# A change to a kernel

A Trainium2 kernel in Tile for eight cores. Each change is traced through the code before it is run; then its result is given, and at the end why.

## The inputs

From the reference program:

~~~python
kernel_name = 'mk_macaron_d1_jaxref_r8_adf06d'
~~~

The reference program's inputs, by name, type and shape, before any split over the cores:

~~~text
L0_attn_x: bfloat16 [4, 512, 256]
L0_attn_wq: bfloat16 [2048, 256]
L0_attn_wk: bfloat16 [512, 256]
L0_attn_wv: bfloat16 [512, 256]
L0_attn_wo: bfloat16 [256, 2048]
L0_attn_key_weights: bfloat16 [16]
L0_ffn_router_w: bfloat16 [256, 8]
L0_ffn_router_b: bfloat16 [8]
L0_ffn_expert_w: bfloat16 [8, 256, 256]
L0_ffn_expert_b: bfloat16 [8, 256]
L0_ffn_proj_w: bfloat16 [256, 256]
L0_ffn_proj_b: bfloat16 [256]
L0_ffn_norm_w: bfloat16 [256]
~~~

## The kernel

This version passes the check below.

~~~python
import numpy as np
import ml_dtypes
from concourse import mybir, bass
from concourse.libnrt import PhysicalAddress, get_dma_mask_from_physical, logical_to_physical_core_id
from concourse.kernels.custom_comms.operand import DstId, remote_transfer
ALL = ("core_a", "core_b", "hbm")
BF = mybir.dt.bfloat16
F32 = mybir.dt.float32
U32 = mybir.dt.uint32
ACT = mybir.ActivationFunctionType
ALU = mybir.AluOpType
PE, POOL, SP = mybir.EngineType.PE, mybir.EngineType.Pool, mybir.EngineType.SP
S, D, E, HD, NH = 512, 256, 8, 128, 16
SCALE = HD ** -0.5
def input_shard_spec():
    return {
        "L0_attn_x": (("core_a", "core_b"), None, None),
        "L0_attn_wq": (ALL, None),
        "L0_attn_wk": (("core_a", "core_b"), "hbm"),
        "L0_attn_wv": (("core_a", "core_b"), "hbm"),
        "L0_attn_wo": (None, ALL),
        "L0_attn_key_weights": (ALL,),
    }
def _tables():
    half = HD // 2
    inv = 1.0 / 10000.0 ** (np.arange(half, dtype=np.float32) / half)
    t = np.zeros((2, 128, 640), np.float32)
    for p in range(2):
        tok = np.concatenate([128 * j + 64 * p + np.arange(64) for j in range(4)]).astype(np.float32)
        ang = inv[:, None] * tok[None, :]
        c, s = np.cos(ang), np.sin(ang)
        t[p, :64, 0:256] = c
        t[p, 64:, 0:256] = c
        t[p, :64, 256:512] = s
        t[p, 64:, 256:512] = -s
        tri = (np.arange(64)[:, None] <= np.arange(64)[None, :]).astype(np.float32)
        oth = np.full((64, 64), float(p), np.float32)
        t[p, :64, 512:576], t[p, 64:, 512:576] = tri, oth
        t[p, :64, 576:640], t[p, 64:, 576:640] = oth, tri
    return t.astype(ml_dtypes.bfloat16)
def _consts():
    c = np.zeros((128, 136), np.float32)
    c[:, :128] = np.eye(128)
    c[:, 128:] = np.arange(8)[None, :]
    return c.astype(ml_dtypes.bfloat16)
def _phys(lg, node):
    return logical_to_physical_core_id(lg, node, trn_type="TRN2")
NARMS = 128 if [_phys(i, 0) for i in range(128)] == [_phys(i, 1) for i in range(128)] else 512
def kernel(tc, ins, outs):
    nc = tc.nc
    x, out = ins["L0_attn_x"], outs[0]
    V, A, G, T, SY = nc.vector, nc.scalar, nc.gpsimd, nc.tensor, nc.sync
    tabs = nc.inline_tensor(_tables(), name="ropemask")
    cons = nc.inline_tensor(_consts(), name="consts")
    import contextlib
    with contextlib.ExitStack() as st:
        cp = st.enter_context(tc.sbuf_pool(name="const", bufs=1))
        wp = st.enter_context(tc.sbuf_pool(name="work", bufs=2))
        pp = st.enter_context(tc.psum_pool(name="ps", bufs=1))
        def sb(shape, dt, name):
            return cp.tile(shape, dt, name=name)
        def ps(tag, bufs, dt=F32, n=512):
            return pp.tile([128, n], dt, name=tag, tag=tag, bufs=bufs)
        pid = SY.partition_id()
        par = SY.snap(pid & 1)
        wqn = sb([128, 2, 256], BF, "wqn")
        wkvn = sb([128, 256], BF, "wkvn")
        won = sb([128, 2, 256], BF, "won")
        kwb = sb([128, 2], BF, "kwb")
        con = sb([128, 136], BF, "con")
        xin = sb([128, 2, 256], BF, "xin")
        ew = sb([128, 2, 8, 256], BF, "ew")
        pw = sb([128, 2, 256], BF, "pw")
        rw = sb([128, 2, 8], BF, "rw")
        nw = sb([128, 256], BF, "nw")
        tab = sb([128, 640], BF, "tab")
        ident = con[:, 0:128]
        iota = con[:, 128:136]
        warm = sb([128, 512], BF, "warm")
        V.memset(warm[:], 0.0)
        brow = sb([128, 2312], BF, "brow")
        V.memset(brow[:, 0:2048], 0.0)
        V.memset(brow[:, 2048:2312], 0.0)
        ones = sb([128, 128], BF, "ones")
        V.memset(ones[:], 1.0)
        eb, pb, rb = brow[:, 0:2048], brow[:, 2048:2304], brow[:, 2304:2312]
        mhalf = sb([128, 1], F32, "mhalf")
        V.memset(mhalf[:], -0.5)
        xv = x[0].rearrange("(q j s i) d -> s q j i d", q=2, j=2, s=2)
        ewv = ins["L0_ffn_expert_w"].rearrange("e (h k) f -> k h e f", k=128)
        for q in range(2):
            SY.dma_start(out=xin[:, q, :], in_=xv[bass.ds(par, 1), q].rearrange("o j i d -> (o j) i d"))
        A.dma_start(out=con[:], in_=cons[:, :])
        for u in range(2):
            for ih in range(2):
                (A if u == 0 else SY).dma_start(out=ew[:, ih, 4 * u:4 * u + 4, :], in_=ewv[:, ih, 4 * u:4 * u + 4, :])
        G.dma_start(out=rw[:], in_=ins["L0_ffn_router_w"].rearrange("(h k) e -> k h e", k=128))
        G.dma_start(out=eb[0:1, :], in_=ins["L0_ffn_expert_b"][:, :].rearrange("e f -> (e f)").unsqueeze(0))
        G.dma_start(out=rb[0:1, :], in_=ins["L0_ffn_router_b"][:].unsqueeze(0))
        G.dma_start(out=pb[0:1, :], in_=ins["L0_ffn_proj_b"][:].unsqueeze(0))
        A.dma_start(out=wqn[:], in_=ins["L0_attn_wq"].rearrange("(h p) i -> p h i", p=128))
        A.dma_start(out=kwb[:], in_=ins["L0_attn_key_weights"][:].partition_broadcast(128))
        SY.dma_start(out=pw[:], in_=ins["L0_ffn_proj_w"].rearrange("(h k) f -> k h f", k=128))
        A.dma_start(out=wkvn[:, 0:128], in_=ins["L0_attn_wk"][:, :])
        SY.dma_start(out=wkvn[:, 128:256], in_=ins["L0_attn_wv"][:, :])
        A.dma_start(out=won[:], in_=ins["L0_attn_wo"].rearrange("(h p) i -> p h i", p=128))
        SY.dma_start(out=nw[:], in_=ins["L0_ffn_norm_w"][:].partition_broadcast(128))
        SY.dma_start(out=tab[:], in_=tabs[bass.ds(par, 1), :, :].rearrange("o p f -> (o p) f"))
        nwh = sb([128, 256], BF, "nwh")
        V.tensor_scalar(out=nwh[:], in0=nw[:], scalar1=0.5, scalar2=None, op0=ALU.mult)
        pwarm = ps("v", 2)
        for _ in range(10):
            T.matmul(pwarm[:], lhsT=warm[:, 0:128], rhs=warm[:], start=True, stop=True)
        wmine = sb([128, 1280], BF, "wmine")
        wall = sb([128, 8, 1280], BF, "wall")
        KK = sb([128, 2, 2, 2, 64, 4], BF, "KK")
        VV = sb([128, 2, 2, 4, 129], BF, "VV")
        fin = sb([128, 2, 2, 4, 256], BF, "fin")
        fs = sb([128, 2, 256], BF, "fs")
        V.memset(VV[:, :, :, :, 128:129], 1.0)
        def layernorm(xa, xnT, q, tag):
            stt = wp.tile([128, 6], F32, name="st" + tag, tag="st")
            V.bn_stats(stt[:], xa)
            mv = wp.tile([128, 2], F32, name="mv" + tag, tag="mv")
            V.bn_aggr(mv[:], stt[:])
            ve = wp.tile([128, 1], F32, name="ve" + tag, tag="ve")
            V.tensor_scalar(out=ve[:], in0=mv[:, 1:2], scalar1=1e-5, scalar2=None, op0=ALU.add)
            rs = wp.tile([128, 1], F32, name="rs" + tag, tag="rs")
            G.tensor_tensor(out=rs[:], in0=ve[:], in1=mhalf[:], op=ALU.pow)
            xn = wp.tile([128, 256], BF, name="xn" + tag, tag="xn")
            V.tensor_scalar(out=xn[:], in0=xa, scalar1=mv[:, 0:1], scalar2=rs[:], op0=ALU.subtract, op1=ALU.mult)
            pt = ps("t", 1, BF, 1024)
            for ih in range(2):
                T.transpose(pt[:, ih * 128:ih * 128 + 128], xn[:, ih * 128:ih * 128 + 128], ident)
            V.tensor_copy(xnT[:, :, q * 128:q * 128 + 128], pt[:, 0:256].rearrange("p (h t) -> p h t", h=2))
        def ffn(xa, q, xo, tag):
            xnT = wp.tile([128, 2, 128], BF, name="xT" + tag, tag="xT")
            layernorm(xa, xnT, 0, tag)
            py = ps("y", 1)
            pl = py[:, 256:264]
            for ih in range(2):
                T.matmul(pl, lhsT=xnT[:, ih, :], rhs=rw[:, ih, :], start=ih == 0, stop=False)
            T.matmul(pl, lhsT=ones[:], rhs=rb[:], start=False, stop=True)
            Ss = wp.tile([128, 8, 256], BF, name="S" + tag, tag="S")
            for u in range(4):
                ph = ps("b", 3)
                T.matmul(ph[:], lhsT=ones[:], rhs=eb[:, 512 * u:512 * u + 512], start=True, stop=False)
                for ih in range(2):
                    T.matmul(ph[:], lhsT=xnT[:, ih, :], rhs=ew[:, ih, 2 * u:2 * u + 2, :], start=False, stop=ih == 1)
                A.activation(out=Ss[:, 2 * u:2 * u + 2, :], in_=ph[:].rearrange("p (e f) -> p e f", e=2), func=ACT.Silu)
            lg = wp.tile([128, 8], F32, name="lg" + tag, tag="lg")
            V.tensor_copy(lg[:], pl)
            mx = wp.tile([128, 8], F32, name="mx" + tag, tag="mx")
            V.max(out=mx[:], in_=lg[:])
            mi = wp.tile([128, 8], U32, name="mi" + tag, tag="mi")
            V.max_index(out=mi[:], in_max=mx[:], in_values=lg[:])
            mf = wp.tile([128, 2], F32, name="mf" + tag, tag="mf")
            V.tensor_copy(mf[:], mi[:, 0:2])
            df = wp.tile([128, 1], F32, name="df" + tag, tag="df")
            V.tensor_tensor(out=df[:], in0=mx[:, 0:1], in1=mx[:, 1:2], op=ALU.subtract)
            th = wp.tile([128, 1], F32, name="th" + tag, tag="th")
            A.activation(out=th[:], in_=df[:], func=ACT.Tanh, scale=0.5)
            w2 = wp.tile([128, 2], F32, name="w2" + tag, tag="w2")
            V.tensor_scalar(out=w2[:, 0:1], in0=th[:], scalar1=0.5, scalar2=0.5, op0=ALU.mult, op1=ALU.add)
            V.tensor_scalar(out=w2[:, 1:2], in0=th[:], scalar1=-0.5, scalar2=0.5, op0=ALU.mult, op1=ALU.add)
            wa = wp.tile([128, 2, 8], F32, name="wa" + tag, tag="wa")
            for k in range(2):
                V.tensor_scalar(out=wa[:, k, :], in0=iota, scalar1=mf[:, k:k + 1], scalar2=w2[:, k:k + 1],
                                op0=ALU.is_equal, op1=ALU.mult)
            we = wp.tile([128, 8], BF, name="we" + tag, tag="we")
            V.tensor_tensor(out=we[:], in0=wa[:, 0, :], in1=wa[:, 1, :], op=ALU.add)
            Dg = wp.tile([128, 8, 128], BF, name="D" + tag, tag="D")
            V.tensor_tensor(out=Dg[:], in0=ident.unsqueeze(1).to_broadcast([128, 8, 128]),
                            in1=we[:].unsqueeze(2).to_broadcast([128, 8, 128]), op=ALU.mult)
            T.matmul(py[:, 0:256], lhsT=ones[:], rhs=pb[:], start=True, stop=False)
            for ih in range(2):
                T.matmul(py[:, ih * 128:ih * 128 + 128], lhsT=xnT[:, ih, :], rhs=ident, start=False, stop=False)
            pc = ps("b", 3)
            for fh in range(2):
                for e in range(8):
                    T.matmul(pc[:, fh * 128:fh * 128 + 128], lhsT=Ss[:, e, fh * 128:fh * 128 + 128], rhs=Dg[:, e, :],
                             start=e == 0, stop=e == 7)
            cT = wp.tile([128, 256], BF, name="cT" + tag, tag="cT")
            V.tensor_copy(cT[:], pc[:, 0:256])
            for fh in range(2):
                T.matmul(py[:, 0:256], lhsT=cT[:, fh * 128:fh * 128 + 128], rhs=pw[:, fh, :], start=False, stop=fh == 1)
            sq = wp.tile([128, 256], F32, name="sq" + tag, tag="sq")
            ss = wp.tile([128, 1], F32, name="ss" + tag, tag="ss")
            A.activation(out=sq[:], in_=py[:, 0:256], func=ACT.Square, accum_out=ss[:])
            ms = wp.tile([128, 1], F32, name="ms" + tag, tag="ms")
            V.tensor_scalar(out=ms[:], in0=ss[:], scalar1=1.0 / 256, scalar2=1e-6, op0=ALU.mult, op1=ALU.add)
            rr = wp.tile([128, 1], F32, name="rr" + tag, tag="rr")
            G.tensor_tensor(out=rr[:], in0=ms[:], in1=mhalf[:], op=ALU.pow)
            yn = wp.tile([128, 256], F32, name="yn" + tag, tag="yn")
            V.scalar_tensor_tensor(out=yn[:], in0=py[:, 0:256], scalar=rr[:], in1=nwh[:], op0=ALU.mult, op1=ALU.mult)
            V.tensor_tensor(out=xo, in0=yn[:], in1=xa, op=ALU.add)
        wqs = sb([128, 2, 256], BF, "wqs")
        for h in range(2):
            V.tensor_scalar(out=wqs[:, h, :], in0=wqn[:, h, :], scalar1=kwb[:, h:h + 1], scalar2=None, op0=ALU.mult)
        pt = ps("t", 1, BF, 1024)
        for ih in range(2):
            for h in range(2):
                T.transpose(pt[:, ih * 256 + h * 128:ih * 256 + h * 128 + 128], wqs[:, h, ih * 128:ih * 128 + 128], ident)
            T.transpose(pt[:, 512 + ih * 128:640 + ih * 128], wkvn[:, ih * 128:ih * 128 + 128], ident)
        V.tensor_copy(wmine[:, 0:768], pt[:, 0:768])
        pt = ps("t", 1, BF, 1024)
        for hh in range(2):
            for oh in range(2):
                T.transpose(pt[:, hh * 256 + oh * 128:hh * 256 + oh * 128 + 128], won[:, oh, hh * 128:hh * 128 + 128], ident)
        V.tensor_copy(wmine[:, 768:1280], pt[:, 0:512])
        cc = st.enter_context(tc.collective(replica_groups=[list(range(8))],
                                            shared_outs=[wall[:], KK[:], VV[:], fin[:]], sems=5))
        s_w, s_k0, s_k1, s_f0, s_f1 = cc.sems
        s_kv = (s_k0, s_k1)
        inc = cc.remote_dma_broadcast_einops(wall[:], wmine[:], remote_sem=s_w, repeat="R p f -> S p R f")
        cc.wait_inc(s_w, inc, acquire=[wall[:]])
        x1 = sb([128, 2, 256], F32, "x1")
        xT2 = sb([128, 2, 256], BF, "xT2")
        for q in range(2):
            ffn(xin[:, q, :], q, x1[:, q, :], "a%d" % q)
        def rope(dst, src, n, q, tag, off):
            ta = wp.tile([128, 8, 128], BF, name="ra" + tag, tag="ra")
            tb = wp.tile([128, 8, 128], BF, name="rb" + tag, tag="rb")
            C = tab[:, q * 128:q * 128 + 128].unsqueeze(1).to_broadcast([128, n, 128])
            for lo, hi, E in ((0, 64, V), (64, 0, off)):
                Sn = tab[hi:hi + 64, 256 + q * 128:384 + q * 128].unsqueeze(1).to_broadcast([64, n, 128])
                E.tensor_tensor(out=tb[lo:lo + 64, 0:n, :], in0=src[hi:hi + 64], in1=Sn, op=ALU.mult)
            V.tensor_tensor(out=ta[:, 0:n, :], in0=src, in1=C, op=ALU.mult)
            for d, ix in dst:
                V.tensor_tensor(out=d, in0=ix(ta), in1=ix(tb), op=ALU.add)
        def par_ix(e):
            return lambda t: t[:, 0:4].rearrange("p g (e i) -> p e g i", e=2)[:, e]
        def kv(q):
            layernorm(x1[:, q, :], xT2, q, "b%d" % q)
            kr = wp.tile([128, 4, 128], BF, name="kr%d" % q, tag="kr")
            pk = ps("b", 3)
            for g in range(4):
                for ih in range(2):
                    T.matmul(pk[:, g * 128:g * 128 + 128], lhsT=wall[:, 2 * g + ih, 512:640],
                             rhs=xT2[:, ih, q * 128:q * 128 + 128], start=ih == 0, stop=ih == 1)
            A.copy(out=kr[:], in_=pk[:].rearrange("p (g t) -> p g t", g=4))
            rope([(KK[:, q, e, e].rearrange("p i g -> p g i"), par_ix(e)) for e in range(2)], kr[:], 4, q, "k%d" % q, V)
            pv = ps("b", 3)
            for ih in range(2):
                T.matmul(pv[:], lhsT=xT2[:, ih, q * 128:q * 128 + 128],
                         rhs=wall[:].rearrange("p (g h) c -> p h g c", h=2)[:, ih, :, 640:768], start=ih == 0, stop=ih == 1)
            for e in range(2):
                A.copy(out=VV[64 * e:64 * e + 64, q, e, :, 0:128],
                       in_=pv[64 * e:64 * e + 64, :].rearrange("p (g d) -> p g d", g=4))
            for arm in tc.SwitchCoreId([POOL], n=NARMS):
                me, pp_ = arm.pa.phys, _phys(arm.logical ^ 1, arm.node_id_4 & 1)
                pa = PhysicalAddress.from_phys(pp_)
                full = get_dma_mask_from_physical(me, pp_)
                engs = [e for e in range(16) if full >> e & 1]
                parts = [sum(1 << e for e in engs[i::4]) for i in range(4)]
                tr = [(KK[:, q, 0, 0], KK[:, q, 0, 1]), (KK[:, q, 1, 1], KK[:, q, 1, 0]),
                      (VV[0:64, q, 0], VV[64:128, q, 0]), (VV[64:128, q, 1], VV[0:64, q, 1])]
                cc.remote_dma_fused([
                    remote_transfer(dst_ids=[DstId(rid=pa.rid, pnc=pa.pnc)], dma_engine_mask=m, remote_sem=s_kv[q].sem, src=a, dst=b)
                    for m, (a, b) in zip(parts, tr)])
            cc.wait_inc(s_kv[q], 16, acquire=[KK[:, q], VV[:, q]])
        Qs = [sb([128, 16, 128], BF, "Q%d" % q) for q in range(2)]
        def qproj(q):
            for g2 in range(2):
                qr = wp.tile([128, 8, 128], BF, name="qr", tag="qr")
                for gg in range(2):
                    pq = ps("b", 3)
                    for k in range(4):
                        h = 8 * g2 + 4 * gg + k
                        for ih in range(2):
                            T.matmul(pq[:, k * 128:k * 128 + 128],
                                     lhsT=wall[:, h // 2, ih * 256 + (h % 2) * 128:ih * 256 + (h % 2) * 128 + 128],
                                     rhs=xT2[:, ih, q * 128:q * 128 + 128], start=ih == 0, stop=ih == 1)
                    A.copy(out=qr[:, 4 * gg:4 * gg + 4, :], in_=pq[:].rearrange("p (g t) -> p g t", g=4))
                rope([(Qs[q][:, 8 * g2:8 * g2 + 8, :], lambda t: t[:])], qr[:], 8, q, "q%d%d" % (q, g2), G)
        PTs = [[sb([128, 2 + 2 * q, 4, 128], BF, "PT%d%d" % (q, i)) for i in range(2)] for q in range(2)]
        for q in range(2):
            for t in PTs[q]:
                V.memset(t[:, 2 * q + 1, :, 0:64], 0.0)
        x2 = sb([128, 2, 256], F32, "x2")
        def attn(q):
            nj = 2 + 2 * q
            po = ps("o", 1)
            for g in range(4):
                PT = PTs[q][g % 2]
                for j in range(nj):
                    c0 = 64 if j == nj - 1 else 0
                    w = 128 - c0
                    pS = ps("b", 3)
                    T.matmul(pS[:, 0:4 * w], lhsT=KK[:, j // 2, j % 2, :, :, g].rearrange("p s i -> p (s i)"),
                             rhs=Qs[q][:, 4 * g:4 * g + 4, c0:128], start=True, stop=True)
                    A.activation(out=PT[:, j, :, c0:128], in_=pS[:, 0:4 * w].rearrange("p (h t) -> p h t", h=4),
                                 func=ACT.Exp, scale=SCALE)
                    if j >= 2 * q:
                        m = tab[:, 512 + 64 * (j % 2):576 + 64 * (j % 2)].unsqueeze(1).to_broadcast([128, 4, 64])
                        V.tensor_tensor(out=PT[:, j, :, c0:c0 + 64], in0=PT[:, j, :, c0:c0 + 64], in1=m, op=ALU.mult)
                On = wp.tile([128, 4, 128], BF, name="On", tag="On")
                for h2 in range(2):
                    pv = ps("v", 2)
                    for k in range(2):
                        h = 2 * h2 + k
                        for j in range(nj):
                            T.matmul(pv[:, k * 129:k * 129 + 129], lhsT=PT[:, j, h, :],
                                     rhs=VV[:, j // 2, j % 2, g, :], start=j == 0, stop=j == nj - 1)
                    pvv = pv[:, 0:258].rearrange("p (h d) -> p h d", h=2)
                    rc = wp.tile([128, 2], F32, name="rc", tag="rc")
                    V.reciprocal(rc[:], pvv[:, :, 128])
                    V.tensor_tensor(out=On[:, 2 * h2:2 * h2 + 2, :], in0=pvv[:, :, 0:128],
                                    in1=rc[:].unsqueeze(2).to_broadcast([128, 2, 128]), op=ALU.mult)
                pt = ps("t", 1, BF, 1024)
                for h in range(4):
                    T.transpose(pt[:, h * 128:h * 128 + 128], On[:, h, :], ident)
                OT = wp.tile([128, 4, 128], BF, name="OT", tag="OT")
                A.copy(out=OT[:], in_=pt[:, 0:512].rearrange("p (h t) -> p h t", h=4))
                for h in range(4):
                    hg = 4 * g + h
                    T.matmul(po[:, 0:256], lhsT=OT[:, h, :],
                             rhs=wall[:, hg // 2, 768 + (hg % 2) * 256:1024 + (hg % 2) * 256],
                             start=hg == 0, stop=hg == 15)
            V.tensor_tensor(out=x2[:, q, :], in0=po[:, 0:256], in1=x1[:, q, :], op=ALU.add)
        def ffn2(q):
            ffn(x2[:, q, :], q, fs[:, q, :], "c%d" % q)
            for arm in tc.SwitchCoreId([POOL], n=NARMS):
                rank = arm.logical % 8
                node = arm.node_id_4 & 1
                me, p0 = arm.pa.phys, _phys(arm.logical - rank, node)
                pa = PhysicalAddress.from_phys(p0)
                full = get_dma_mask_from_physical(me, p0)
                engs = [e for e in range(16) if full >> e & 1]
                r64 = 64 * (rank & 1)
                cc.remote_dma_fused([remote_transfer(
                    dst_ids=[DstId(rid=pa.rid, pnc=pa.pnc)], dma_engine_mask=sum(1 << e for e in engs[s::2]),
                    remote_sem=(s_f0, s_f1)[q].sem, src=fs[64 * s:64 * s + 64, q, :],
                    dst=fin[r64:r64 + 64, q, s, rank // 2, :]) for s in range(2)])
        kv(0)
        qproj(0)
        kv(1)
        attn(0)
        qproj(1)
        ffn2(0)
        attn(1)
        ffn2(1)
        ov = out.rearrange("b (j p) d -> j p b d", p=128)
        for arm in tc.SwitchCoreId([POOL, SP], n=NARMS):
            if arm.logical % 8:
                continue
            node = arm.node_id_4 & 1
            tot = sum(bin(get_dma_mask_from_physical(_phys(arm.logical + r, node), arm.pa.phys)).count("1") for r in range(8))
            for q in range(2):
                cc.wait_inc((s_f0, s_f1)[q], tot, acquire=[fin[:, q]])
                for s in range(2):
                    SY.dma_start(out=ov[2 * q + s], in_=fin[:, q, s])
~~~

## The check

Each version is built for the chip and then run in the instruction-level simulator with its race detector on. The run must end, and the outputs must be finite and agree with the reference within bounds. A version can fail by a data race, a semaphore race, a deadlock, NaN or inf, wrong values, a read of memory that it has not written, or a refusal by the build. The simulator fills memory that was never written with NaN and refuses most reads of bytes that still belong to an earlier tile. Tile gives a tile its slot at its first write; tiles of one tag take their slots in the order in which the code first writes them, while other ready work may be reordered; a deadlock over slots is found when the kernel is built.

## Change 1, to the kernel above

~~~diff
--- before.py
+++ after.py
@@ -108,6 +108,10 @@
         SY.dma_start(out=tab[:], in_=tabs[bass.ds(par, 1), :, :].rearrange("o p f -> (o p) f"))
         nwh = sb([128, 256], BF, "nwh")
         V.tensor_scalar(out=nwh[:], in0=nw[:], scalar1=0.5, scalar2=None, op0=ALU.mult)
+        prime = sb([128, 1], F32, "prime")
+        A.activation(out=prime[:], in_=mhalf[:], func=ACT.Silu)
+        idrep = sb([128, 128, 8], BF, "idrep")
+        V.tensor_copy(idrep[:], ident.unsqueeze(2).to_broadcast([128, 128, 8]))
         pwarm = ps("v", 2)
         for _ in range(10):
             T.matmul(pwarm[:], lhsT=warm[:, 0:128], rhs=warm[:], start=True, stop=True)
@@ -123,77 +127,67 @@
             V.bn_stats(stt[:], xa)
             mv = wp.tile([128, 2], F32, name="mv" + tag, tag="mv")
             V.bn_aggr(mv[:], stt[:])
-            ve = wp.tile([128, 1], F32, name="ve" + tag, tag="ve")
-            V.tensor_scalar(out=ve[:], in0=mv[:, 1:2], scalar1=1e-5, scalar2=None, op0=ALU.add)
             rs = wp.tile([128, 1], F32, name="rs" + tag, tag="rs")
-            G.tensor_tensor(out=rs[:], in0=ve[:], in1=mhalf[:], op=ALU.pow)
+            G.tensor_scalar(out=rs[:], in0=mv[:, 1:2], scalar1=1e-5, scalar2=-0.5, op0=ALU.add, op1=ALU.pow)
             xn = wp.tile([128, 256], BF, name="xn" + tag, tag="xn")
-            V.tensor_scalar(out=xn[:], in0=xa, scalar1=mv[:, 0:1], scalar2=rs[:], op0=ALU.subtract, op1=ALU.mult)
+            G.tensor_scalar(out=xn[:], in0=xa, scalar1=mv[:, 0:1], scalar2=rs[:], op0=ALU.subtract, op1=ALU.mult)
             pt = ps("t", 1, BF, 1024)
             for ih in range(2):
                 T.transpose(pt[:, ih * 128:ih * 128 + 128], xn[:, ih * 128:ih * 128 + 128], ident)
             V.tensor_copy(xnT[:, :, q * 128:q * 128 + 128], pt[:, 0:256].rearrange("p (h t) -> p h t", h=2))
         def ffn(xa, q, xo, tag):
-            xnT = wp.tile([128, 2, 128], BF, name="xT" + tag, tag="xT")
+            def t(n, shape, dt=F32):
+                return wp.tile([128] + shape, dt, name=n + tag, tag=n)
+            xnT = t("xT", [2, 128], BF)
             layernorm(xa, xnT, 0, tag)
             py = ps("y", 1)
             pl = py[:, 256:264]
             for ih in range(2):
                 T.matmul(pl, lhsT=xnT[:, ih, :], rhs=rw[:, ih, :], start=ih == 0, stop=False)
             T.matmul(pl, lhsT=ones[:], rhs=rb[:], start=False, stop=True)
-            Ss = wp.tile([128, 8, 256], BF, name="S" + tag, tag="S")
+            lg, mx, mi, mf, df, th = t("lg", [8]), t("mx", [8]), t("mi", [8], U32), t("mf", [2]), t("df", [1]), t("th", [1])
+            w2, wa, we = t("w2", [2]), t("wa", [2, 8]), t("we", [8], BF)
+            V.tensor_copy(lg[:], pl)
+            V.max(out=mx[:], in_=lg[:])
+            V.tensor_tensor(out=df[:], in0=mx[:, 0:1], in1=mx[:, 1:2], op=ALU.subtract)
+            A.activation(out=th[:], in_=df[:], func=ACT.Tanh, scale=0.5)
+            V.max_index(out=mi[:], in_max=mx[:], in_values=lg[:])
+            V.tensor_copy(mf[:], mi[:, 0:2])
+            V.tensor_scalar(out=w2[:, 0:1], in0=th[:], scalar1=0.5, scalar2=0.5, op0=ALU.mult, op1=ALU.add)
+            V.tensor_scalar(out=w2[:, 1:2], in0=th[:], scalar1=-0.5, scalar2=0.5, op0=ALU.mult, op1=ALU.add)
+            for k in range(2):
+                V.tensor_scalar(out=wa[:, k, :], in0=iota, scalar1=mf[:, k:k + 1], scalar2=w2[:, k:k + 1],
+                                op0=ALU.is_equal, op1=ALU.mult)
+            V.tensor_tensor(out=we[:], in0=wa[:, 0, :], in1=wa[:, 1, :], op=ALU.add)
+            Dg = t("D", [128, 8], BF)
+            V.tensor_tensor(out=Dg[:], in0=idrep[:], in1=we[:].unsqueeze(1).to_broadcast([128, 128, 8]), op=ALU.mult)
+            Ss = t("S", [8, 256], BF)
             for u in range(4):
                 ph = ps("b", 3)
                 T.matmul(ph[:], lhsT=ones[:], rhs=eb[:, 512 * u:512 * u + 512], start=True, stop=False)
                 for ih in range(2):
                     T.matmul(ph[:], lhsT=xnT[:, ih, :], rhs=ew[:, ih, 2 * u:2 * u + 2, :], start=False, stop=ih == 1)
                 A.activation(out=Ss[:, 2 * u:2 * u + 2, :], in_=ph[:].rearrange("p (e f) -> p e f", e=2), func=ACT.Silu)
-            lg = wp.tile([128, 8], F32, name="lg" + tag, tag="lg")
-            V.tensor_copy(lg[:], pl)
-            mx = wp.tile([128, 8], F32, name="mx" + tag, tag="mx")
-            V.max(out=mx[:], in_=lg[:])
-            mi = wp.tile([128, 8], U32, name="mi" + tag, tag="mi")
-            V.max_index(out=mi[:], in_max=mx[:], in_values=lg[:])
-            mf = wp.tile([128, 2], F32, name="mf" + tag, tag="mf")
-            V.tensor_copy(mf[:], mi[:, 0:2])
-            df = wp.tile([128, 1], F32, name="df" + tag, tag="df")
-            V.tensor_tensor(out=df[:], in0=mx[:, 0:1], in1=mx[:, 1:2], op=ALU.subtract)
-            th = wp.tile([128, 1], F32, name="th" + tag, tag="th")
-            A.activation(out=th[:], in_=df[:], func=ACT.Tanh, scale=0.5)
-            w2 = wp.tile([128, 2], F32, name="w2" + tag, tag="w2")
-            V.tensor_scalar(out=w2[:, 0:1], in0=th[:], scalar1=0.5, scalar2=0.5, op0=ALU.mult, op1=ALU.add)
-            V.tensor_scalar(out=w2[:, 1:2], in0=th[:], scalar1=-0.5, scalar2=0.5, op0=ALU.mult, op1=ALU.add)
-            wa = wp.tile([128, 2, 8], F32, name="wa" + tag, tag="wa")
-            for k in range(2):
-                V.tensor_scalar(out=wa[:, k, :], in0=iota, scalar1=mf[:, k:k + 1], scalar2=w2[:, k:k + 1],
-                                op0=ALU.is_equal, op1=ALU.mult)
-            we = wp.tile([128, 8], BF, name="we" + tag, tag="we")
-            V.tensor_tensor(out=we[:], in0=wa[:, 0, :], in1=wa[:, 1, :], op=ALU.add)
-            Dg = wp.tile([128, 8, 128], BF, name="D" + tag, tag="D")
-            V.tensor_tensor(out=Dg[:], in0=ident.unsqueeze(1).to_broadcast([128, 8, 128]),
-                            in1=we[:].unsqueeze(2).to_broadcast([128, 8, 128]), op=ALU.mult)
             T.matmul(py[:, 0:256], lhsT=ones[:], rhs=pb[:], start=True, stop=False)
             for ih in range(2):
                 T.matmul(py[:, ih * 128:ih * 128 + 128], lhsT=xnT[:, ih, :], rhs=ident, start=False, stop=False)
             pc = ps("b", 3)
             for fh in range(2):
                 for e in range(8):
-                    T.matmul(pc[:, fh * 128:fh * 128 + 128], lhsT=Ss[:, e, fh * 128:fh * 128 + 128], rhs=Dg[:, e, :],
+                    T.matmul(pc[:, fh * 128:fh * 128 + 128], lhsT=Ss[:, e, fh * 128:fh * 128 + 128], rhs=Dg[:, :, e],
                              start=e == 0, stop=e == 7)
-            cT = wp.tile([128, 256], BF, name="cT" + tag, tag="cT")
-            V.tensor_copy(cT[:], pc[:, 0:256])
+            cT = t("cT", [256], BF)
+            A.copy(out=cT[:], in_=pc[:, 0:256])
             for fh in range(2):
                 T.matmul(py[:, 0:256], lhsT=cT[:, fh * 128:fh * 128 + 128], rhs=pw[:, fh, :], start=False, stop=fh == 1)
-            sq = wp.tile([128, 256], F32, name="sq" + tag, tag="sq")
-            ss = wp.tile([128, 1], F32, name="ss" + tag, tag="ss")
-            A.activation(out=sq[:], in_=py[:, 0:256], func=ACT.Square, accum_out=ss[:])
-            ms = wp.tile([128, 1], F32, name="ms" + tag, tag="ms")
-            V.tensor_scalar(out=ms[:], in0=ss[:], scalar1=1.0 / 256, scalar2=1e-6, op0=ALU.mult, op1=ALU.add)
-            rr = wp.tile([128, 1], F32, name="rr" + tag, tag="rr")
-            G.tensor_tensor(out=rr[:], in0=ms[:], in1=mhalf[:], op=ALU.pow)
-            yn = wp.tile([128, 256], F32, name="yn" + tag, tag="yn")
+            sq, ss, rr, yn = t("sq", [256]), t("ss", [1]), t("rr", [1]), t("yn", [256])
+            A.activation(out=sq[:], in_=py[:, 0:256], func=ACT.Square, scale=1.0 / 16, accum_out=ss[:])
+            G.tensor_scalar(out=rr[:], in0=ss[:], scalar1=1e-6, scalar2=-0.5, op0=ALU.add, op1=ALU.pow)
             V.scalar_tensor_tensor(out=yn[:], in0=py[:, 0:256], scalar=rr[:], in1=nwh[:], op0=ALU.mult, op1=ALU.mult)
             V.tensor_tensor(out=xo, in0=yn[:], in1=xa, op=ALU.add)
+        x1 = sb([128, 2, 256], F32, "x1")
+        xT2 = sb([128, 2, 256], BF, "xT2")
+        ffn(xin[:, 0, :], 0, x1[:, 0, :], "a0")
         wqs = sb([128, 2, 256], BF, "wqs")
         for h in range(2):
             V.tensor_scalar(out=wqs[:, h, :], in0=wqn[:, h, :], scalar1=kwb[:, h:h + 1], scalar2=None, op0=ALU.mult)
@@ -202,25 +196,22 @@
             for h in range(2):
                 T.transpose(pt[:, ih * 256 + h * 128:ih * 256 + h * 128 + 128], wqs[:, h, ih * 128:ih * 128 + 128], ident)
             T.transpose(pt[:, 512 + ih * 128:640 + ih * 128], wkvn[:, ih * 128:ih * 128 + 128], ident)
-        V.tensor_copy(wmine[:, 0:768], pt[:, 0:768])
+        A.copy(out=wmine[:, 0:768], in_=pt[:, 0:768])
         pt = ps("t", 1, BF, 1024)
         for hh in range(2):
             for oh in range(2):
                 T.transpose(pt[:, hh * 256 + oh * 128:hh * 256 + oh * 128 + 128], won[:, oh, hh * 128:hh * 128 + 128], ident)
-        V.tensor_copy(wmine[:, 768:1280], pt[:, 0:512])
+        A.copy(out=wmine[:, 768:1280], in_=pt[:, 0:512])
         cc = st.enter_context(tc.collective(replica_groups=[list(range(8))],
                                             shared_outs=[wall[:], KK[:], VV[:], fin[:]], sems=5))
         s_w, s_k0, s_k1, s_f0, s_f1 = cc.sems
         s_kv = (s_k0, s_k1)
         inc = cc.remote_dma_broadcast_einops(wall[:], wmine[:], remote_sem=s_w, repeat="R p f -> S p R f")
         cc.wait_inc(s_w, inc, acquire=[wall[:]])
-        x1 = sb([128, 2, 256], F32, "x1")
-        xT2 = sb([128, 2, 256], BF, "xT2")
-        for q in range(2):
-            ffn(xin[:, q, :], q, x1[:, q, :], "a%d" % q)
+        ffn(xin[:, 1, :], 1, x1[:, 1, :], "a1")
         def rope(dst, src, n, q, tag, off):
-            ta = wp.tile([128, 8, 128], BF, name="ra" + tag, tag="ra")
-            tb = wp.tile([128, 8, 128], BF, name="rb" + tag, tag="rb")
+            ta = wp.tile([128, 4, 128], BF, name="ra" + tag, tag="ra")
+            tb = wp.tile([128, 4, 128], BF, name="rb" + tag, tag="rb")
             C = tab[:, q * 128:q * 128 + 128].unsqueeze(1).to_broadcast([128, n, 128])
             for lo, hi, E in ((0, 64, V), (64, 0, off)):
                 Sn = tab[hi:hi + 64, 256 + q * 128:384 + q * 128].unsqueeze(1).to_broadcast([64, n, 128])
@@ -261,18 +252,17 @@
             cc.wait_inc(s_kv[q], 16, acquire=[KK[:, q], VV[:, q]])
         Qs = [sb([128, 16, 128], BF, "Q%d" % q) for q in range(2)]
         def qproj(q):
-            for g2 in range(2):
-                qr = wp.tile([128, 8, 128], BF, name="qr", tag="qr")
-                for gg in range(2):
-                    pq = ps("b", 3)
-                    for k in range(4):
-                        h = 8 * g2 + 4 * gg + k
-                        for ih in range(2):
-                            T.matmul(pq[:, k * 128:k * 128 + 128],
-                                     lhsT=wall[:, h // 2, ih * 256 + (h % 2) * 128:ih * 256 + (h % 2) * 128 + 128],
-                                     rhs=xT2[:, ih, q * 128:q * 128 + 128], start=ih == 0, stop=ih == 1)
-                    A.copy(out=qr[:, 4 * gg:4 * gg + 4, :], in_=pq[:].rearrange("p (g t) -> p g t", g=4))
-                rope([(Qs[q][:, 8 * g2:8 * g2 + 8, :], lambda t: t[:])], qr[:], 8, q, "q%d%d" % (q, g2), G)
+            for g in range(4):
+                qr = wp.tile([128, 4, 128], BF, name="qr", tag="qr")
+                pq = ps("b", 3)
+                for k in range(4):
+                    h = 4 * g + k
+                    for ih in range(2):
+                        T.matmul(pq[:, k * 128:k * 128 + 128],
+                                 lhsT=wall[:, h // 2, ih * 256 + (h % 2) * 128:ih * 256 + (h % 2) * 128 + 128],
+                                 rhs=xT2[:, ih, q * 128:q * 128 + 128], start=ih == 0, stop=ih == 1)
+                A.copy(out=qr[:], in_=pq[:].rearrange("p (g t) -> p g t", g=4))
+                rope([(Qs[q][:, 4 * g:4 * g + 4, :], lambda t: t[:])], qr[:], 4, q, "q%d%d" % (q, g), G)
         PTs = [[sb([128, 2 + 2 * q, 4, 128], BF, "PT%d%d" % (q, i)) for i in range(2)] for q in range(2)]
         for q in range(2):
             for t in PTs[q]:
@@ -293,7 +283,7 @@
                                  func=ACT.Exp, scale=SCALE)
                     if j >= 2 * q:
                         m = tab[:, 512 + 64 * (j % 2):576 + 64 * (j % 2)].unsqueeze(1).to_broadcast([128, 4, 64])
-                        V.tensor_tensor(out=PT[:, j, :, c0:c0 + 64], in0=PT[:, j, :, c0:c0 + 64], in1=m, op=ALU.mult)
+                        G.tensor_tensor(out=PT[:, j, :, c0:c0 + 64], in0=PT[:, j, :, c0:c0 + 64], in1=m, op=ALU.mult)
                 On = wp.tile([128, 4, 128], BF, name="On", tag="On")
                 for h2 in range(2):
                     pv = ps("v", 2)
~~~

### Trace

1. The hunks in order.
 - Hunk 1: adds `prime` [128,1] F32 with a Silu on `mhalf`, and `idrep` [128,128,8] BF copied from `ident`.
 - Hunk 2, layernorm: `ve` goes; `rs` and `xn` become `G.tensor_scalar`.
 - Hunk 2, ffn: a local helper `t(n, shape, dt)` makes work tiles with tag `n`. The router chain moves ahead of the experts. `Dg` becomes [128,128,8], read as `Dg[:, :, e]`. `cT` goes to the scalar engine. `ms` goes, with `scale=1.0 / 16` in the Square.
 - Hunk 2, end, and hunk 3: `x1`, `xT2` and `ffn(..., "a0")` move ahead of the weight transposes. The two `wmine` copies move to the scalar engine. `a1` comes after `cc.wait_inc(s_w, ...)`. Rope tiles shrink from 8 to 4 heads.
 - Hunk 4: `qproj` runs four trips of 4 heads.
 - Hunk 5: the causal mask multiply moves to GpSimd.

2. `prime` and `idrep`. `V.memset(mhalf[:], -0.5)` stands well before `A.activation(out=prime[:], in_=mhalf[:], func=ACT.Silu)`, so the source is written. `prime` is never read. Does `idrep` read `con` before it is loaded? `A.dma_start(out=con[:], in_=cons[:, :])` comes earlier in the code, and Tile orders the read behind that DMA through the tile. `idrep[p,t,e] = ident[p,t]` comes from a zero-step last dimension on a read, which repeats a source only. The copy writes 128*8 elements per partition, all of `idrep`. The new tiles add 2048 + 4 bytes, and the smaller rope and query tiles give back more.

3. Layernorm arithmetic. `G.tensor_scalar(out=rs[:], in0=mv[:, 1:2], scalar1=1e-5, scalar2=-0.5, op0=ALU.add, op1=ALU.pow)` gives (var + 1e-5)^-0.5, the same as the removed add and the pow against `mhalf`. Is every operand legal on GpSimd? `mv`, `rs`, `xa` and `xn` are all SBUF tiles (`xa` is a slice of `xin`, `x1` or `x2`). The Trainium skill bars GpSimd from PSUM only, and no PSUM operand is here. The scalars `mv[:, 0:1]` and `rs[:]` are both F32. The unchanged kernel already evaluated pow on this engine as `tensor_tensor`; for an immediate-scalar pow the Trainium skill does not say, which leaves a small residue of doubt about the build.

4. Two dependent Pool instructions in a row. `rs` is written by GpSimd and read by the next GpSimd instruction. The Trainium skill's GPSIMD page warns that consecutive Pool instructions are no barrier when a different core wrote the partitions. Here partition p of `rs` is written and read by the same core, since both operands start at partition 0 with 128 partitions, and Tile records the read-after-write and emits the needed wait. It closes on Tile's wait. The cross-partition case, rope's `out=tb[lo:lo + 64...]` with `src[hi:hi + 64]`, reads `qr`, which the scalar engine wrote, and its consumer is the vector engine.

5. The router chain. `lg` reads `pl = py[:, 256:264]` after the bias matmul with `stop=True`. Then `mx`, `df`, `th`, `mi`, `mf`, `w2`, `wa` and `we` follow; each read has an earlier write under the same name: `df` from `mx`, `th` from `df`, `mf` from `mi`, `w2` from `th`, `wa` from `mf` and `w2`. Tanh now precedes the four Silu activations. Can the scalar engine's queue block the tensor engine into a cycle? Tanh waits on `df`, which waits on `pl`, whose three matmuls read `xnT`, `rw`, `rb` and `ones`. None of those wait on a Silu. The chain is acyclic.

6. The zero region in `py`. `T.matmul(py[:, 0:256], lhsT=ones[:], rhs=pb[:], start=True, stop=False)` clears written-bits for the whole bank, `pl` included. Does anything accumulate into `pl` later? No; its group closed and its data stays. The later groups write columns 0:256 only: identity matmuls at `ih * 128` and the projection add to bits set by the bias matmul. The vector read of `pl` and the tensor write of the same bank are serialised by Tile's same-bank tracking.

7. `Dg`. With `in1=we[:].unsqueeze(1).to_broadcast([128, 128, 8])`, element [p,t,e] is ident[p,t]*we[p,e]. First trip e=0 reads `Dg[:, :, 0]`, step 8 elements, 128 columns; middle trip e=4 starts at offset 4; last trip e=7 starts at offset 7 and ends at 127*8+7 = 1023, the last element. Each is the diagonal matrix with gate e, the same as the old `Dg[:, e, :]`. A strided SBUF moving operand only costs speed. Both inputs of the product start at partition 0, so the quadrant rule is met.

8. `pc` and the Square. The two fh groups share a bank: fh=0 finishes at e=7 before fh=1's `start` clears bits, and nothing accumulates into columns 0:128 afterwards. `A.copy(out=cT[:], in_=pc[:, 0:256])` is a legal scalar read of PSUM. With scale 1/16, sum((y/16)^2) = sum(y^2)/256, so `ss` holds the mean, and adding 1e-6 then pow -0.5 reproduces the old `rr`. `ss` is F32.

9. Slots and tags. Helper tags xT, lg, mx, mi, mf, df, th, w2, wa, we, D, S, cT, sq, ss, rr and yn do not meet st, mv, rs, xn, ra, rb, kr, qr, rc, On or OT. PSUM tags give y 1, b 3, v 2, t 1, o 1, eight banks, unchanged. Could a single "t" slot deadlock now that a0 precedes the weights? Order on "t": a0's `pt`, read by its `V.tensor_copy`; the first weight `pt`, read by `A.copy(out=wmine[:, 0:768]...)`; the second, read by the next copy; then a1's. Each is drained before the next first write, and no drain depends on a later one. On "b", `ph` u=3 reuses u=0's slot after its Silu; `pc` then needs the slot of u=1, which its Silu frees. "y": a1's `pl` waits for a0's `yn`, which needs nothing from a1.

10. a0 before the collective. Does a0 touch `wall` or anything that the wait acquires? It uses `xin`, `rw`, `rb`, `eb`, `ew`, `pb`, `pw`, `ones`, `nwh`, `idrep` and `con`, all written earlier. `wmine` is filled in 0:768 and 768:1280, complete before `cc.remote_dma_broadcast_einops(wall[:], wmine[:], ...)`. Only the writing engine differs. Semaphore names and counts are unchanged. `x1` and `xT2` are declared before first use.

11. Rope and qproj. `n` is 4 in both callers and `ta`, `tb` are [128,4,128]. Trip g=0 writes `Qs` heads 0:4, g=2 writes 8:12, g=3 writes 12:16; h = 4*g + k runs 0..15. `lambda t: t[:]` now has the destination's shape, and `par_ix` still slices 0:4. Each `pq` writes four groups of 128 columns, one bank. All of `Qs` is covered.

12. The mask on GpSimd. `G.tensor_tensor(out=PT[:, j, :, c0:c0 + 64], ...)` has `PT` and `tab` in SBUF, legal. For q=0, j=0: c0=0; j=1: c0=64. For q=1, j=2 and j=3 likewise. Exp on the scalar engine writes first, the multiply follows, `PT` is then a matmul operand; Tile orders all three. Reuse of `PTs[q][g % 2]` at g=2 waits on g=0's matmuls. Could the multiply wait behind the Pool's remote-send blocks for ever? The send after `ffn2(0)` depends on `fs[:, 0]`, which needs only `attn(0)`, and `attn(1)`'s masks come later in code.

13. Weighing. No fault was found. The riskiest new accesses are the stepped `Dg[:, :, e]`, closed by `in1=we[:].unsqueeze(1).to_broadcast([128, 128, 8])` filling all 1024 elements, and GpSimd's scalar-form pow, whose acceptance is the main residue. The forecast is that the version passes.

Verdict before the run: it passes the check (chance of passing: 87 in 100).

### Result

The version was refused by the build.

~~~text
AssertionError: tensor_scalar on nc.gpsimd: op0=add and op1=pow must each be one of bypass, add, subtract, mult, max, min, is_equal, is_gt, is_ge, is_le, is_lt, the Pool engine's TENSOR_SCALAR op set (neuron-cc: NCC_IXCG966 "Instruction engine check failed (Pool)"; a bit-vector op pair is a Vector-engine-only form there, NCC_IBIR766). not_equal and the bit-vector ops run on nc.vector.tensor_scalar; divide, pow, mod and abs_max on neither engine's tensor_scalar
~~~

## Trying a fix

The build refuses a `tensor_scalar` on `nc.gpsimd` with `op0=add` and `op1=pow`: the message's Pool set for this instruction holds `add` but no `pow`, and it adds that `nc.vector.tensor_scalar` takes no `pow` either. The change wrote that pair twice: for `rs` in `layernorm` (`scalar1=1e-5`, `scalar2=-0.5`) and for `rr` in `ffn` (`scalar1=1e-6`, `scalar2=-0.5`). Before it, each power was a `G.tensor_tensor` with `mhalf`, a form that built. A repair has to keep each power off `tensor_scalar` and supply the sum first. Both places are mended, with the add kept on GpSimd as the change wished. The new `xn` line uses `subtract` and `mult`, both in the printed set, so it stays.

~~~diff
--- before.py
+++ after.py
@@ -129,5 +129,7 @@
             V.bn_aggr(mv[:], stt[:])
             rs = wp.tile([128, 1], F32, name="rs" + tag, tag="rs")
-            G.tensor_scalar(out=rs[:], in0=mv[:, 1:2], scalar1=1e-5, scalar2=-0.5, op0=ALU.add, op1=ALU.pow)
+            ve = wp.tile([128, 1], F32, name="ve" + tag, tag="ve")
+            G.tensor_scalar(out=ve[:], in0=mv[:, 1:2], scalar1=1e-5, scalar2=None, op0=ALU.add)
+            G.tensor_tensor(out=rs[:], in0=ve[:], in1=mhalf[:], op=ALU.pow)
             xn = wp.tile([128, 256], BF, name="xn" + tag, tag="xn")
             G.tensor_scalar(out=xn[:], in0=xa, scalar1=mv[:, 0:1], scalar2=rs[:], op0=ALU.subtract, op1=ALU.mult)
@@ -183,5 +185,7 @@
             sq, ss, rr, yn = t("sq", [256]), t("ss", [1]), t("rr", [1]), t("yn", [256])
             A.activation(out=sq[:], in_=py[:, 0:256], func=ACT.Square, scale=1.0 / 16, accum_out=ss[:])
-            G.tensor_scalar(out=rr[:], in0=ss[:], scalar1=1e-6, scalar2=-0.5, op0=ALU.add, op1=ALU.pow)
+            ms = t("ms", [1])
+            G.tensor_scalar(out=ms[:], in0=ss[:], scalar1=1e-6, scalar2=None, op0=ALU.add)
+            G.tensor_tensor(out=rr[:], in0=ms[:], in1=mhalf[:], op=ALU.pow)
             V.scalar_tensor_tensor(out=yn[:], in0=py[:, 0:256], scalar=rr[:], in1=nwh[:], op0=ALU.mult, op1=ALU.mult)
             V.tensor_tensor(out=xo, in0=yn[:], in1=xa, op=ALU.add)
~~~

Each power is again the `tensor_tensor` form with `mhalf` that the passing kernel built, and each sum uses `add`, which the message allows. `ve` and `ms` add two tags of [128, 1] F32, two slots each, written and read at the same partitions. The Square keeps `scale=1.0 / 16`, so no second division by 256 is wanted. What remains is a later fault that the build's refusal hid, in the reordered work or the moved mask; that risk is small. Chance of passing: 88 in 100.

The patched version passed the check.

The run confirms that the patched version passes the check; it was not run on a chip. The patch cures the fault for the check, with the sums and powers unchanged. It gives up only the fusion of add and power into one instruction, at both places, and keeps the adds on GpSimd. The two places were mended together, so no run shows either alone.

## Why change 1 failed

What decides the case is the set of operations that `tensor_scalar` accepts on one engine. That rule comes from the message. Before the change, layernorm's add was a `V.tensor_scalar`, the second sum was a `V.tensor_scalar` with mult and add, and each power was a `G.tensor_tensor` with the whole tile `mhalf` as exponent, so no `tensor_scalar` carried a power.

On a chip. The build refuses this version, so no program exists and nothing reaches a chip.

The trace in hindsight. Step 3 went wrong. It asked whether every operand was legal on GpSimd and answered for memory, "no PSUM operand is here", and for the dtype of the scalars, but not for the operations. It noted that pow had run there "as `tensor_tensor`", yet passed on with "a small residue of doubt". That gave too much weight to an operation being accepted by another instruction of the same engine. Step 8 took the same form for `rr` and checked only its arithmetic and the dtype of `ss`; step 13 named the point as the main residue but still found no fault and forecast a pass.

The printed code gave a hint: the passing kernel wrote `G.tensor_tensor(out=rs[:], in0=ve[:], in1=mhalf[:], op=ALU.pow)`, with a tile `mhalf` kept only to hold the exponent, and a separate `V.tensor_scalar` for the add. The full list of operations was in the message only.

Steps 5, 7 and 9 to 12, and step 8 apart from its `rr` instruction, hold as far as the patched version shows; it keeps those lines and passed.

To carry over. When a change fuses two operations into one `tensor_scalar`, check each op against the op set of that instruction on its engine, not merely against what the engine does in `tensor_tensor`; by the message, pow is allowed in `tensor_scalar` on neither GpSimd nor the vector engine.
